# A change to a kernel

A Trainium2 kernel in raw Bass. Each change is traced through the code before it is run; then its result is given, and at the end why.

## The inputs

The reference program's inputs, by name, type and shape:

~~~text
L0_attn_x: float32 [8, 1024, 256]
L0_attn_w_down_q: float32 [128, 256]
L0_attn_w_down_kv: float32 [128, 256]
L0_attn_w_up_q: float32 [1024, 128]
L0_attn_w_up_k: float32 [1024, 128]
L0_attn_w_up_v: float32 [1024, 128]
L0_attn_w_out: float32 [256, 1024]
L0_attn_ln_scale: float32 [256]
L0_attn_ln_bias: float32 [256]
L0_ffn_gate_W: float32 [256, 8]
L0_ffn_W1: float32 [8, 256, 128]
L0_ffn_b1: float32 [8, 128]
L0_ffn_W2: float32 [8, 128, 256]
L0_ffn_b2: float32 [8, 256]
L0_ffn_Ws1: float32 [256, 128]
L0_ffn_bs1: float32 [128]
L0_ffn_Ws2: float32 [128, 256]
L0_ffn_bs2: float32 [256]
L0_ffn_route_scale: float32 []
~~~

## The kernel

This version passes the check below. Parts that the changes do not touch are left out, as marked.

~~~python
import concourse.bass as bass
from concourse import mybir
from contextlib import ExitStack
class Once:
    def __init__(self, eng):
        self.eng, self.seen = eng, {}
    def wait_ge(self, sem, value):
        if self.seen.get(sem.name, 0) < value:
            self.eng.wait_ge(sem, value)
            self.seen[sem.name] = value
class Signal:
    def __init__(self, sem, by=1, begun=0):
        self.sem, self.by, self.at, self.n = sem, by, {}, begun
    def expect(self, keys):
        for key in keys:
            self.n += self.by
            self.at[key if isinstance(key, tuple) else (key,)] = self.n
        return self
    def __call__(self, *key):
        return self.sem, self.at[key]
    def past(self, *key):
        return self.sem, self.at.get(key, 0)
class Banks:
    def __init__(self, n, uses):
        self.of = {use: i % n for i, use in enumerate(uses)}
        self.before = {use: uses[i - n] if i >= n else None for i, use in enumerate(uses)}
def macaron_kernel(nc, a, out):
    fp32, fp32r, bf16 = mybir.dt.float32, mybir.dt.float32r, mybir.dt.bfloat16
    ALU, ACT, AX = mybir.AluOpType, mybir.ActivationFunctionType, mybir.AxisListType
    NB, S, D = 8, 1024, 256
    T = S // 128
    E, H = 8, 128
    NE = E + 1
    G = 2 * E + 1
    GK = 32 + G
    GF0 = 64
    NP = 8
    GP = 2
    NPT = 6
    NAT = 4
    NH = 4
    NX = 3
    EPS = 1e-5
    SCALE = 0.125
    BIG = 3.0e38
    LAG = 3
    AHEAD = 3
    def rows(x, b):
        return x[b * S:(b + 1) * S, :].rearrange("(i p) d -> p i d", p=128)
    x1 = nc.dram_tensor("x1", [NB * S, D], fp32, kind="Internal").ap()
    x2 = nc.dram_tensor("x2", [NB * S, D], fp32, kind="Internal").ap()
    ctx = ExitStack()
    X0 = ctx.enter_context(nc.sbuf_tensor("X0", [128, T, D], fp32))
    Y0 = ctx.enter_context(nc.sbuf_tensor("Y0", [128, T, D], fp32))
    XS = ctx.enter_context(nc.sbuf_tensor("XS", [128, T, D], fp32))
    ident = ctx.enter_context(nc.sbuf_tensor("ident", [128, 128], fp32))
    lns = ctx.enter_context(nc.sbuf_tensor("lns", [128, 4], fp32))
    WD = [ctx.enter_context(nc.sbuf_tensor(x, [128, 2 * 128], fp32)) for x in ("WDq", "WDkv")]
    WU = [ctx.enter_context(nc.sbuf_tensor(x, [128, S], fp32)) for x in ("WQ", "WK")]
    gWp = ctx.enter_context(nc.sbuf_tensor("gWp", [128, 2, 128], fp32r))
    b2s = ctx.enter_context(nc.sbuf_tensor("b2s", [GK, D], fp32r))
    sel, desc = (ctx.enter_context(nc.sbuf_tensor(x, [n, E], fp32)) for x, n in (("sel", 2 * E), ("desc", 128)))
    rsc, b1 = (ctx.enter_context(nc.sbuf_tensor(x, [128, n], fp32)) for x, n in (("rsc", 1), ("b1", NE)))
    ahead = Signal(ctx.enter_context(nc.semaphore("ahead")), 16).expect(range(5))
    def once():
        return [("stats", i) for i in range(4)] + [("spread", 0), None, None] + [("norm", i) for i in range(4)]
    counts = {}
    def ffn(tag, src, dst, second, held):
        with ExitStack() as local:
            def sb(name, shape, dt):
                return local.enter_context(nc.sbuf_tensor(tag + name, shape, dt))
            def sig(name, by=1):
                before = counts.get(name)
                counts[name] = now = Signal(before.sem if before else ctx.enter_context(nc.semaphore("f" + name)), by,
                                            before.n if before else 0)
                return now
            W2h, W2l = sb("W2h", [128, NE * D], fp32r), sb("W2l", [128, NE * D], fp32r)
            W1h, W1l = sb("W1h", [128, NE, 2, H], fp32r), sb("W1l", [128, NE, 2, H], fp32r)
            gWf = sb("gWf", [128, 2 * E], fp32)
            LT = sb("LT", [2 * E, S], fp32)
            GB = [sb(f"GB{i}", [128, E, 512], fp32) for i in range(2)]
            W1f, W2f = (g[:, :, :].rearrange("p e n -> p (e n)")[:, 0:NE * 2 * H] for g in GB)
            b2f = sb("b2f", [GK, D], fp32)
            XB = [X0, XS, sb("XB2", [128, T, D], fp32)]
            XH = [sb(f"XH{i}", [128, 2, S], fp32r) for i in range(2)]
            XL = [sb(f"XL{i}", [128, 2, S], fp32r) for i in range(2)]
            ST, MV, RS = sb("ST", [128, T, 6], fp32), sb("MV", [128, T, 2], fp32), sb("RS", [128, T], fp32)
            HALF = sb("HALF", [128, T], fp32)
            EG, SC = sb("EG", [128, T * E], fp32), sb("SC", [128, T, E], fp32)
# ... lines 90 to 92 left out
            DN, WA, WB = sb("DN", [128, T], fp32), sb("WA", [128, T], fp32), sb("WB", [128, T], fp32)
            GF = sb("GF", [128, T, E], fp32)
            G2 = sb("G2", [128, T, GF0 + E], fp32r)
            GT = [sb(f"GT{i}", [GK, S], fp32r) for i in range(2)]
            GR = [sb(f"GR{i}", [GF0 + E, S], fp32) for i in range(2)]
            GD = [nc.dram_tensor(f"{tag}GD{i}", [E, S], fp32, kind="Internal").ap() for i in range(2)]
            HB = [sb(f"HB{i}", [128, 512], fp32) for i in range(NH)]
            GF32 = [sb(f"GF32{i}", [128, 512], fp32) for i in range(NH)]
            GH = [sb(f"GH{i}", [128, 512], fp32r) for i in range(NH)]
            GL = [sb(f"GL{i}", [128, 512], fp32r) for i in range(NH)]
            PO = local.enter_context(nc.psum_tensor(tag + "PO", [128, 1024], fp32))
            PS = [local.enter_context(nc.psum_tensor(f"{tag}PS{i}", [128, 512], fp32)) for i in range(2)]
            PM = [local.enter_context(nc.psum_tensor(f"{tag}PM{i}", [128, 512], fp32)) for i in range(4)]
            units = [(b, t, e) for b in range(NB) for t in range(2) for e in range(NE)]
            N = len(units)
            last_unit = {b: 18 * b + 17 for b in range(NB)}
            def prepare(b):
                normed = [s and (s[0], b, 0, s[1]) for s in once()] if b or not second else []
                picks = [("pick", b, i) for i in range(8)]
                return (normed + [None] + [("turn", b, t, c) for t in range(2) for c in range(2)] + [None]
                        + [("logit", b, t) for t in range(2)] + [None, ("choose", b)] + picks
                        + [None] * 4 + [("gates", b)])
            def after():
                again = [s and (s[0], NB, r, s[1]) for r in range(2) for s in once()]
                return [None] * (2 * LAG + 2) + [("next", 0), None, None] + again if not second else []
            order, first = [], prepare(0)
            k = first.index(("turn", 0, 1, 1)) + 1
            order += first[:k] + [("w1",)] + first[k:-1] + [("w2",)] + [("up", n) for n in range(AHEAD)]
            ready = first[-1:]
            for n in range(N + LAG):
                if n < N:
                    b, t, e = units[n]
                    if t == 0 and e == 0:
                        order += ready
                        ready = prepare(b + 1) if b + 1 < NB else after()
                    if n >= AHEAD:
                        order.append(("up", n))
                    order.append(("gate", n))
                order += ready[:1]
                ready = ready[1:]
# ... lines 133 to 139 left out
            def named(*names):
                return [step for step in order if step[0] in names]
            batches, halves = [(b,) for b in range(NB)], [(b, t) for b in range(NB) for t in range(2)]
            loaded = [sig(f"ld{i}", 16).expect([(b,) for b in range(i, NB, NX) if b or not second]) for i in range(NX)]
            stored = [sig(f"st{i}", 16).expect([(b,) for b in range(i, NB, NX)]) for i in range(NX)]
            small, firsts = sig("w0", 16).expect(range(0 if second else 6)), sig("w1", 16).expect(range(1))
            seconds = sig("w2", 16).expect(["w2"] if second else ["b2", "w2"])
            pool_w = sig("wp").expect(["half", "zeros", "one", "ones", "w2"] if second else
                                      ["half", "zero", "zeros", "one", "ones", "gate", "b2", "w2"])
            act_w = sig("wa").expect(["w1", "w2"] if second else ["gate", "w1", "b2", "w2"])
            dve_w = sig("wd").expect(["w1"])
            stats = sig("stats").expect([s[1:3] for s in named("spread")])
            means = sig("means").expect([s[1:3] for s in named("spread")])
            scales = sig("scales", 2).expect([s[1:3] for s in named("spread")])
            normed = sig("normed").expect([s[1:3] for s in named("norm") if s[3] == 3])
            turned, high, low = (sig(x).expect([s[1:] for s in named("turn")]) for x in ("turned", "high", "low"))
            logits, logit_out = sig("logits").expect(halves), sig("logito").expect(halves)
# ... lines 157 to 159 left out
            spread = [[sig(f"gb{t}{e}", 16).expect(batches) for e in range(E)] for t in range(2)]
            upped, acted = sig("up").expect(range(N)), sig("acted").expect(range(N))
            gated = sig("gated").expect([n for n in range(N) if units[n][2] < E])
            high_h, low_h, downed = sig("highh").expect(range(N)), sig("lowh").expect(range(N)), sig("down").expect(range(N))
            biased = sig("biased").expect([(b, t, i) for b, t in halves for i in range(4)])
            added = sig("added").expect([(b, t, i) for b, t in halves for i in range(2)])
            fetched, residue = sig("fetched", 16).expect(range(1)), sig("residue").expect(range(1))
            def gate_ready(n):
                return gated(n) if units[n][2] < E else acted(n)
            wide = Banks(3, [s for s in order if s[0] in ("turn", "up")])
            wides = PS + PM[3:]
            narrow = Banks(3, [u for s in named("logit", "choose", "gates")
                               for u in ([s] if s[0] != "gates" else [s + (0,), s + (1,)])])
            def freed(use):
                if use[0] == "turn":
                    return low(*use[1:])
                if use[0] == "up":
                    return acted(use[1])
                if use[0] == "logit":
                    return logit_out(*use[1:])
                if use[0] == "choose":
                    return sigm(use[1])
                return gate_out(use[1], use[2])
            def tensor(pe):
                def take(ring, use):
                    if ring.before[use]:
                        pe.wait_ge(*freed(ring.before[use]))
                    return ring.of[use]
                for step in order:
                    name = step[0]
                    if name == "turn":
                        _, b, t, c = step
                        bank = wides[take(wide, step)]
                        if b or not second:
                            pe.wait_ge(*normed(b, 0))
                        pe.wait_ge(*small.past(5))
# ... lines 196 to 199 left out
                    elif name == "logit":
# ... lines 201 to 203 left out
                        pe.wait_ge(*low(b, 1, 1))
                        pe.wait_ge(*act_w.past("gate"))
                        pe.wait_ge(*pool_w.past("gate"))
                        for c in range(2):
                            pe.eng.matmul(bank[:, :], gWp[:, c, :], XH[b % 2][:, c, sl], start=c == 0, stop=False)
                            ins = pe.eng.matmul(bank[:, :], gWp[:, c, :], XL[b % 2][:, c, sl], start=False, stop=c == 1)
                        ins.then_inc(logits.sem)
                    elif name == "choose":
# ... lines 212 to 218 left out
                    elif name == "gates":
                        _, b = step
                        for t in range(2):
# ... lines 222 to 226 left out
                            ins.then_inc(gate_t.sem)
                    elif name == "up":
                        n = step[1]
                        b, t, e = units[n]
                        sl = slice(t * 512, (t + 1) * 512)
                        bank = wides[take(wide, step)]
                        pe.wait_ge(*low(b, 1, 1))
                        pe.wait_ge(*dve_w("w1"))
                        for c in range(2):
                            pe.eng.matmul(bank[:, :], W1l[:, e, c, :], XH[b % 2][:, c, sl], start=c == 0, stop=False)
                            pe.eng.matmul(bank[:, :], W1h[:, e, c, :], XL[b % 2][:, c, sl], start=False, stop=False)
                            ins = pe.eng.matmul(bank[:, :], W1h[:, e, c, :], XH[b % 2][:, c, sl], start=False, stop=c == 1)
                        ins.then_inc(upped.sem)
                    elif name == "down":
                        n = step[1]
                        b, t, e = units[n]
                        cols = slice(e * D, (e + 1) * D)
                        pe.wait_ge(*low_h(n))
                        pe.wait_ge(*pool_w("w2"))
                        for i in range(4):
                            o, tok = PO[:, i * D:(i + 1) * D], slice(i * 128, (i + 1) * 128)
                            if n and e == 0 and i % 2 == 0:
                                before = units[n - 1]
                                pe.wait_ge(*added(before[0], before[1], i // 2))
                            pe.eng.matmul(o, GH[n % NH][:, tok], W2h[:, cols], start=e == 0 and i % 2 == 0, stop=False,
                                          skip_group_check=True)
                            pe.eng.matmul(o, GH[n % NH][:, tok], W2l[:, cols], start=False, stop=False, skip_group_check=True)
                            ins = pe.eng.matmul(o, GL[n % NH][:, tok], W2h[:, cols], start=False, stop=False,
                                                skip_group_check=True)
                        ins.then_inc(downed.sem)
                        if e == NE - 1:
                            pe.wait_ge(*gate_out(b, 1))
                            for i in range(4):
                                tok = slice(t * 512 + i * 128, t * 512 + (i + 1) * 128)
                                pe.eng.matmul(PO[:, i * D:(i + 1) * D], GT[b % 2][:, tok], b2s[:, :], start=False,
                                              stop=True, skip_group_check=True).then_inc(biased.sem)
            def scalar(act):
                if not second:
                    act.wait_ge(*small(5))
                    act.wait_ge(*pool_w("zero"))
                    act.eng.activation(gWp[:, :, 0:E], gWf[:, :].rearrange("p (c e) -> p c e", c=2), ACT.Copy).then_inc(act_w.sem)
                for step in order:
                    name = step[0]
                    if name == "w1":
                        act.wait_ge(*firsts(0))
                        act.eng.activation(W1h[:, :, :, :], W1f.rearrange("p (e c n) -> p e c n", e=NE, c=2),
                                           ACT.Copy).then_inc(act_w.sem)
                    elif name == "w2":
                        act.wait_ge(*seconds("w2"))
                        if not second:
                            act.eng.activation(b2s[:, :], b2f[:, :], ACT.Copy).then_inc(act_w.sem)
                        act.eng.activation(W2h[:, :], W2f, ACT.Copy).then_inc(act_w.sem)
                    elif name == "turn":
                        _, b, t, c = step
# ... lines 281 to 296 left out
                    elif name == "gates":
                        _, b = step
                        for t in range(2):
# ... lines 300 to 304 left out
                            act.eng.activation(GR[b % 2][GF0:, sl], bank[GF0:GF0 + E, :], ACT.Copy).then_inc(gate_out.sem)
                            act.eng.activation(GT[b % 2][:, sl], bank[0:GK, :], ACT.Copy).then_inc(gate_out.sem)
                    elif name == "up":
                        n = step[1]
                        b, t, e = units[n]
                        act.wait_ge(*upped(n))
                        if n >= NH:
                            act.wait_ge(*(gate_ready(n - NH) if e < E else low_h(n - NH)))
                        act.eng.activation((HB if e < E else GF32)[n % NH][:, :], wides[wide.of[step]][:, :], ACT.Gelu,
                                           bias=b1[:, e:e + 1]).then_inc(acted.sem)
                    elif name == "split":
                        n = step[1]
                        act.wait_ge(*gate_ready(n))
                        act.wait_ge(*downed.past(n - NH))
                        act.eng.activation(GH[n % NH][:, :], GF32[n % NH][:, :], ACT.Copy).then_inc(high_h.sem)
            def vector(dve):
                def then(ins):
                    ins.then_inc(picked.sem)
                    then.done += 1
                    dve.wait_ge(picked.sem, then.done)
                then.done = picked(0)[1] - 26
                def wide_of(x):
                    return x[:, :].unsqueeze(2).broadcast_to([128, T, E])
                descending = desc[:, :].unsqueeze(1).broadcast_to([128, T, E])
                for step in order:
                    name = step[0]
                    if name == "w1":
                        dve.wait_ge(*firsts(0))
                        dve.wait_ge(*act_w("w1"))
                        dve.eng.tensor_tensor(W1l[:, :, :, :], W1f.rearrange("p (e c n) -> p e c n", e=NE, c=2),
                                              W1h[:, :, :, :], ALU.subtract).then_inc(dve_w.sem)
                    elif name in ("stats", "spread", "norm"):
                        _, b, r, i = step
                        X = Y0 if r else X0 if b == NB else XB[b % NX]
                        if name == "stats":
                            if b == NB:
                                dve.wait_ge(*(normed(NB, 0) if r else fetched(0)))
                            else:
# ... lines 343 to 355 left out
                        else:
# ... lines 357 to 363 left out
                            for k in (2 * i, 2 * i + 1):
                                ins = dve.eng.tensor_scalar(Y0[:, k, :], X[:, k, :], MV[:, k, 0:1], RS[:, k:k + 1],
                                                            ALU.subtract, ALU.mult)
                            if i == 3:
                                ins.then_inc(normed.sem)
                    elif name == "turn":
# ... lines 370 to 372 left out
                        dve.eng.tensor_tensor(XL[b % 2][:, c, sl], wides[wide.of[step]][:, :], XH[b % 2][:, c, sl],
                                              ALU.subtract).then_inc(low.sem)
                    elif name == "pick":
                        _, b, i = step
# ... lines 377 to 383 left out
                        elif i in (1, 3):
                            scores, best = (SC, M1) if i == 1 else (S2, M2)
                            if i == 3:
                                then(dve.eng.scalar_tensor_tensor(out=S2[:, :, :], in0=O1[:, :, :], scalar=-BIG,
                                                                  in1=SC[:, :, :], op0=ALU.mult, op1=ALU.add))
                            then(dve.eng.tensor_reduce(best[:, :], scores[:, :, :], AX.X, ALU.max, negate=False))
                            then(dve.eng.tensor_tensor(EQ[:, :, :], scores[:, :, :], wide_of(best), ALU.is_equal))
                        elif i in (2, 4):
                            hot = O1 if i == 2 else O2
                            then(dve.eng.tensor_tensor(EQ[:, :, :], EQ[:, :, :], descending, ALU.mult))
                            then(dve.eng.tensor_reduce(F1[:, :], EQ[:, :, :], AX.X, ALU.max, negate=False))
                            then(dve.eng.tensor_tensor(hot[:, :, :], EQ[:, :, :], wide_of(F1), ALU.is_equal))
                        elif i == 5:
# ... lines 397 to 404 left out
                        else:
                            dve.wait_ge(*pool_w("ones"))
                            then(dve.eng.tensor_copy(G2[:, :, 0:E], GF[:, :, :]))
                            dve.eng.tensor_copy(G2[:, :, 32:32 + E], GF[:, :, :]).then_inc(picked.sem)
                            dve.eng.tensor_copy(G2[:, :, GF0:].bitcast(fp32), GF[:, :, :]).then_inc(picked.sem)
                            dve.eng.tensor_tensor(G2[:, :, E:2 * E], GF[:, :, :], G2[:, :, 0:E], ALU.subtract).then_inc(picked.sem)
                            dve.eng.tensor_tensor(G2[:, :, 32 + E:32 + 2 * E], GF[:, :, :], G2[:, :, 0:E],
                                                  ALU.subtract).then_inc(picked.sem)
                            then.done += 4
                            assert then.done == picked(b)[1]
                    elif name == "gate":
                        n = step[1]
                        b, t, e = units[n]
                        if e < E:
                            dve.wait_ge(*acted(n))
                            dve.wait_ge(*spread[t][e](b))
                            dve.wait_ge(*low_h.past(n - NH))
                            dve.eng.tensor_tensor(GF32[n % NH][:, :], HB[n % NH][:, :], GB[t][:, e, :],
                                                  ALU.mult).then_inc(gated.sem)
                    elif name == "down":
                        n = step[1]
                        b, t, e = units[n]
                        if e == NE - 1:
                            for i in range(2):
                                x = XB[b % NX][:, 4 * t + 2 * i:4 * t + 2 * i + 2, :]
                                o = PO[:, 2 * i * D:(2 * i + 2) * D].rearrange("p (i d) -> p i d", d=D)
                                dve.wait_ge(*biased(b, t, 2 * i + 1))
                                dve.eng.scalar_tensor_tensor(out=x, in0=o, scalar=0.5, in1=x, op0=ALU.mult,
                                                             op1=ALU.add).then_inc(added.sem)
            def gpsimd(pool):
                pool.eng.memset(HALF[:, :], -0.5).then_inc(pool_w.sem)
                pool.wait_ge(*pool_w("half"))
                if not second:
                    pool.eng.memset(gWp[:, :, :].bitcast(fp32), 0.0).then_inc(pool_w.sem)
                pool.eng.memset(G2[:, :, :].bitcast(fp32), 0.0).then_inc(pool_w.sem)
                pool.wait_ge(*pool_w("zeros"))
                for i in (G - 1, GK - 1):
                    pool.eng.memset(G2[:, :, i:i + 1].bitcast(fp32), 1.0).then_inc(pool_w.sem)
                if not second:
                    pool.wait_ge(*small(5))
                    pool.wait_ge(*act_w("gate"))
                    pool.eng.tensor_tensor(gWp[:, :, E:2 * E], gWf[:, :].rearrange("p (c e) -> p c e", c=2), gWp[:, :, 0:E],
                                           ALU.subtract).then_inc(pool_w.sem)
                for step in order:
                    name = step[0]
                    if name == "spread":
                        _, b, r, _ = step
                        pool.wait_ge(*means(b, r))
                        pool.eng.tensor_scalar(RS[:, :], MV[:, :, 1], EPS, None, ALU.add).then_inc(scales.sem)
                        pool.wait_ge(scales.sem, scales(b, r)[1] - 1)
                        pool.eng.tensor_tensor(RS[:, :], RS[:, :], HALF[:, :], ALU.pow).then_inc(scales.sem)
                    elif name == "w2":
                        pool.wait_ge(*act_w("w2"))
                        pool.wait_ge(*seconds("w2"))
                        if not second:
                            pool.eng.tensor_tensor(b2s[32:GK, :], b2f[32:GK, :], b2s[32:GK, :], ALU.subtract).then_inc(pool_w.sem)
                            pool.wait_ge(*pool_w("b2"))
                        pool.eng.tensor_tensor(W2l[:, :], W2f, W2h[:, :], ALU.subtract).then_inc(pool_w.sem)
                        pool.wait_ge(*pool_w("w2"))
                    elif name == "split":
                        n = step[1]
                        pool.wait_ge(*high_h(n))
                        pool.wait_ge(*downed.past(n - NH))
                        pool.eng.tensor_tensor(GL[n % NH][:, :], GF32[n % NH][:, :], GH[n % NH][:, :],
                                               ALU.subtract).then_inc(low_h.sem)
            def sync(sp):
                def load(b):
                    sp.wait_ge(*stored[b % NX].past(b - NX))
                    sp.eng.dma_start(XB[b % NX][:, :, :], rows(src, b)).then_inc(loaded[b % NX].sem, 16)
                if not second:
                    load(0)
                    for x, name in ((ident, "ident"), (gWf, "gate"), (sel, "sel"), (rsc, "rs"), (desc, "desc"), (b1, "b1")):
                        sp.eng.dma_start(x[:, :], a[name]).then_inc(small.sem, 16)
                sp.eng.dma_start(W1f, a["W1"]).then_inc(firsts.sem, 16)
                if not second:
                    sp.eng.dma_start(b2f[:, :], a["b2"]).then_inc(seconds.sem, 16)
                sp.eng.dma_start(W2f, a["W2"]).then_inc(seconds.sem, 16)
                for sem, count in held:
                    sp.wait_ge(sem, count)
                for b in range(1, NX):
                    load(b)
                for step in order:
                    name = step[0]
                    if name == "gates":
                        _, b = step
                        for t in range(2):
                            sl = slice(t * 512, (t + 1) * 512)
                            if b == 0:
                                sp.wait_ge(*(pool_w("w2") if t else dve_w("w1")))
                            sp.wait_ge(gate_out.sem, gate_out(b, t)[1] - 1)
                            for e in range(E):
                                sp.wait_ge(*spread[t][e].past(b - 2))
                            sp.eng.dma_start(GD[b % 2][:, sl], GR[b % 2][GF0:GF0 + E, sl]).then_inc(landed[t].sem, 16)
                        for t in range(2):
                            sl = slice(t * 512, (t + 1) * 512)
                            sp.wait_ge(*landed[t](b))
                            for e in range(E):
                                if b:
                                    sp.wait_ge(*gated(18 * (b - 1) + 9 * t + e))
                                line = GD[b % 2][e:e + 1, sl].broadcast_to([128, 512])
                                sp.eng.dma_start(GB[t][:, e, :], line).then_inc(spread[t][e].sem, 16)
                    elif name == "down":
                        b, t, e = units[step[1]]
                        if t == 1 and e == NE - 1:
                            sp.wait_ge(*added(b, 1, 1))
                            sp.eng.dma_start(rows(dst, b), XB[b % NX][:, :, :]).then_inc(stored[b % NX].sem, 16)
                            if b + NX < NB:
                                load(b + NX)
                    elif name == "next":
                        for x, source in ((lns, "ln"), (WD[0], "wdq"), (WD[1], "wdkv"), (WU[0], "wq"), (WU[1], "wk")):
# ... lines 515 to 517 left out
                        sp.eng.dma_start(X0[:, :, :], rows(dst, 0)).then_inc(fetched.sem, 16)
                for b in range(NB - NX, NB - 1 if not second else NB):
                    sp.wait_ge(*stored[b % NX](b))
            launch(tensor, scalar, vector, gpsimd, sync)
# ... lines 522 to 525 left out
            def _(eng):
                tensor(Once(eng))
            @block.scalar
            def _(eng):
                scalar(Once(eng))
            @block.vector
            def _(eng):
                vector(Once(eng))
            @block.gpsimd
            def _(eng):
                gpsimd(Once(eng))
            @block.sync
            def _(eng):
                sync(Once(eng))
    def attention(src, dst, held):
        with ExitStack() as local:
            def sb(name, shape, dt):
                return local.enter_context(nc.sbuf_tensor("at" + name, shape, dt))
            def sig(name, by=1):
                return Signal(ctx.enter_context(nc.semaphore("at" + name)), by)
            WV, WO = sb("WV", [128, S], fp32), sb("WO", [128, NP * D], fp32)
            COS, SIN = sb("COS", [128, S], fp32), sb("SIN", [128, S], fp32)
            ones = sb("ones", [128, 64], fp32)
            XB, Y = [X0, XS], Y0
            ST, MV, RS = sb("ST", [128, T, 6], fp32), sb("MV", [128, T, 2], fp32), sb("RS", [128, T], fp32)
            HALF, NG = sb("HALF", [128, T], fp32), sb("NG", [128, T], fp32)
            A, B = sb("A", [128, 2 * T], fp32), sb("B", [128, 2 * T], fp32)
            C = [[sb(f"CQ{i}", [128, S], fp32), sb(f"CKV{i}", [128, S], fp32)] for i in range(2)]
            HT = sb("HT", [128, 2, 512], fp32)
            U = sb("U", [128, 2, S], fp32)
            R = [sb(f"R{i}", [128, 512], fp32) for i in range(2)]
            VT = [sb(f"VT{i}", [128, 512], fp32) for i in range(2)]
            QH, QL, KH, KL = ([sb(f"{x}{i}", [128, S], fp32r) for i in range(2)] for x in ("QH", "QL", "KH", "KL"))
            SH = [sb(f"SH{t}", [128, 2, 512], fp32) for t in range(2)]
            V = [sb(f"V{i}", [128, T, 128], fp32) for i in range(2)]
            PT = [sb(f"PT{i}", [128, 2, 512], fp32) for i in range(NPT)]
            R, VT = R + [PT[1][:, h, :] for h in range(2)], VT + [PT[2][:, h, :] for h in range(2)]
            ACC = [sb(f"ACC{i}", [128, 2, 512], fp32) for i in range(3)]
            RSUM, RQ = [sb(f"RSUM{i}", [128, S], fp32) for i in range(2)], sb("RQ", [128, 2, 16], fp32)
            RI = sb("RI", [128, 16], fp32)
            RD = [nc.dram_tensor(f"atRD{i}", [2, S], fp32, kind="Internal").ap() for i in range(2)]
            AT = sb("AT", [128, NAT, S], fp32)
            NM = sb("NM", [128, 2, 2, 4, 2], fp32)
            MC, ML = sb("MC", [128, 2, 2, 4], fp32), [sb(f"ML{t}", [8, 128], fp32) for t in range(2)]
            MD = [nc.dram_tensor(f"atMD{i}", [2, 2 * 512], fp32, kind="Internal").ap() for i in range(2)]
            PO = local.enter_context(nc.psum_tensor("atPO", [128, 512], fp32))
            PS = [local.enter_context(nc.psum_tensor(f"atPS{i}", [128, 2, 512], fp32)) for i in range(3)]
            OT = local.enter_context(nc.psum_tensor("atOT", [128, 512], fp32))
            HI = [slice(0, 64), slice(64, 128)]
            NN = NB * NP
            PER = 8
            begin, early, late, end = ((0, 0), {}), ((0, 1), {}), ((1, 0), {}), ((1, 1), {})
            def at(table, m, period, *steps):
                (tick, _), steps_of = table
                steps_of.setdefault(2 * (PER * (m - 1) + period) + tick, []).extend(steps)
            TURNS = [(-21, late), (-20, late), (-17, early), (-17, late), (-9, early), (-9, late), (-8, early), (-8, late)]
# ... lines 582 to 629 left out
            def tile(name, x):
                n, r = divmod(x, 2 * T)
                return [(name, n, r // T, r % T)] if 0 <= n < NN else []
            def most_of(x):
                n, r = divmod(x + 14, 2 * T)
                return [("most", n, r // 2, r % 2)] if 0 <= n < NN else []
            def gathers(attends):
                return [("gather",) + s[1:] for s in attends if s[3] % 4 and s[1:3] + (s[3] // 4,) != (NN - 1, 1, 1)]
            def others_of(x):
                return [step for (tick, _), table in (begin, early, late, end) if tick == x % 2 for step in table.pop(x, [])]
            order, held = [], []
            for x in range(-42, 2 * PER * (NN + 4), 3):
# ... lines 642 to 648 left out
                order += tile("fill", x + 3) + others_of(x + 1) + tile("fill", x + 4) + now + gathers(now) + others_of(x + 2)
            assert not any(table for _, table in (begin, early, late, end))
            def events(*names):
                return [step[1:] for step in order if step[0] in names]
            def filler(n, t, j):
                x = (2 * n + t) * T + j
                return 2 if x % 3 == 2 else x % 2
            SEQ = {(0, 0): 0, (1, 0): 1, (1, 1): 2, (0, 1): 3}
            def swap_of(n, i, t):
                at_ = SEQ[i, t]
                before = [x for x, y in SEQ.items() if y == (at_ - 2) % 4][0]
                if n == 0:
                    return at_, None
                if n == 1 and at_ < 2:
                    return at_, (0, *[x for x, y in SEQ.items() if y == at_][0])
                return at_ % 2, (n, *before) if at_ >= 2 else (n - 1, *before)
# ... lines 665 to 696 left out
            def group(n):
                return n - n % GP + GP - 1
            def acc(n, t, half):
                return (2 * (2 * n + t) + half) % 3
            def summed_before(n, t, half):
                use = 2 * (2 * n + t) + half - 3
                return summed.past(use // 4, use // 2 % 2)
            def earlier(n, t, j, by):
                k = (2 * n + t) * T + j - by
                return (k // T // 2, k // T % 2, k % T) if k >= 0 else None
# ... lines 707 to 714 left out
            def place(use):
                return room.get(use, OT[:, :])
            def buffer(b, t):
                return PT[0] if (b, t) == (0, 1) else HT
            FREED = {"turn": hidden, "latent": latent_out, "raise": cosine, "value": value_out,
# ... lines 720 to 722 left out
            def tensor(pe):
                def free(use):
                    before = other_before.get(use)
                    if before:
                        pe.wait_ge(*FREED[before[0]](*before[1:]))
                def take(use):
                    before = ring.before[use]
                    if before:
                        pe.wait_ge(*(grown if before[0] == "score" else most_out)(*before[1:]))
                    else:
                        for i in (2 * ring.of[use] + 6, 2 * ring.of[use] + 7):
                            pe.wait_ge(*FREED[first[i][0]](*first[i][1:]))
                    return PS[ring.of[use]]
                for step in order:
# ... lines 737 to 860 left out
            def scalar(act):
                for step in order:
                    name = step[0]
                    if name == "norm":
                        _, b, k = step
                        X = X0 if b == NB else XB[b % 2]
# ... lines 867 to 926 left out
            def vector(dve):
                for step in order:
                    name = step[0]
                    if name == "stats":
                        _, b, i = step
                        X = X0 if b == NB else XB[b % 2]
# ... lines 933 to 962 left out
                    elif name == "qlow":
                        _, n = step
                        dve.wait_ge(*high(n, 0))
                        dve.wait_ge(*score.past(n - 2, 1, T - 1))
                        dve.eng.tensor_tensor(QL[n % 2][:, :], U[:, 0, :], QH[n % 2][:, :], ALU.subtract).then_inc(qlow.sem)
                    elif name == "most":
                        _, n, q, t = step
# ... lines 970 to 978 left out
                    elif name == "minus":
                        _, n, t = step
                        dve.wait_ge(*most_out(n, 4 * t + 3, 1))
                        dve.wait_ge(*row.past(n - 1, t))
                        dve.eng.tensor_reduce(MC[:, t, :, :], NM[:, t, :, :, :], AX.X, ALU.min, negate=False).then_inc(minus.sem)
                    elif name == "sum" and step[1] == NN - 1:
                        _, n, t = step
# ... lines 986 to 992 left out
                    elif name == "inverse":
# ... lines 994 to 996 left out
                        dve.eng.tensor_reduce(RI[:, :], RQ[:, :, :].rearrange("p h i -> p i h"), AX.X, ALU.add,
                                              negate=False).then_inc(inverse.sem)
                        dve.wait_ge(inverse.sem, inverse(n)[1] - 1)
                        dve.eng.reciprocal(RI[:, :], RI[:, :]).then_inc(inverse.sem)
# ... lines 1001 to 1010 left out
            def gpsimd(pool):
                pool.eng.memset(HALF[:, :], -0.5).then_inc(made.sem)
                pool.eng.memset(ones[:, :], 1.0).then_inc(made.sem)
                pool.wait_ge(*made(1))
                for step in order:
# ... lines 1016 to 1020 left out
                        def then(k, ins):
                            ins.then_inc(scales.sem)
                            pool.wait_ge(*scales(b, k))
# ... lines 1024 to 1040 left out
                    elif name == "rotate":
# ... lines 1042 to 1045 left out
                        pool.wait_ge(*cosine(n, i, t))
                        pool.eng.tensor_tensor(U[:, i, sl], U[:, i, sl], VT[k][:, :], ALU.subtract).then_inc(rotated.sem)
                    elif name == "divide":
                        _, n, t = step
# ... lines 1050 to 1053 left out
                    elif name == "klow":
                        _, n = step
                        pool.wait_ge(*high(n, 1))
                        pool.wait_ge(*score.past(n - 2, 1, T - 1))
                        pool.eng.tensor_tensor(KL[n % 2][:, :], U[:, 1, :], KH[n % 2][:, :], ALU.subtract).then_inc(klow.sem)
                    elif name == "gather":
                        _, n, t, j = step
# ... lines 1061 to 1068 left out
            def sync(sp):
                def load(b, u):
                    some = slice(2 * u, 2 * u + 2)
                    sp.wait_ge(*stored[u].past(b - 2))
                    sp.eng.dma_start(XB[b % 2][:, some, :], rows(src, b)[:, some, :]).then_inc(loaded[u].sem, 16)
# ... lines 1074 to 1081 left out
                for step in order:
# ... lines 1083 to 1103 left out
                    elif name == "invert":
# ... lines 1105 to 1107 left out
                        for h in range(2):
                            for half in range(2):
                                row_ = 64 * h + 32 * half
                                line = RSUM[n % 2][row_:row_ + 1, :].rearrange("o (p i) -> o p i", i=16)
                                sp.eng.dma_start(RQ[HI[h], half, :], line).then_inc(columns.sem, 16)
                    elif name == "inverse":
                        _, n = step
# ... lines 1115 to 1141 left out
def _tables(np):
    inv = 1.0 / 10000.0 ** (np.arange(0, 64, 2, dtype=np.float32) / 64)
    freqs = np.outer(np.arange(1024, dtype=np.float32), inv)
    cos = np.concatenate([np.cos(freqs), np.cos(freqs)], -1)[:, ::2]
    sin = np.concatenate([np.sin(freqs), np.sin(freqs)], -1)[:, ::2]
    dim = np.arange(128) % 64 // 2
    sign = np.where(np.arange(128) % 2 == 0, -1.0, 1.0).astype(np.float32)
    return cos[:, dim].T.astype(np.float32), (sin[:, dim].T * sign[:, None]).astype(np.float32)
def kernel(**inputs):
# ... lines 1151 to 1159 left out
    def chunks(w):
        return w.reshape(-1, 128, w.shape[1]).transpose(1, 0, 2).reshape(128, -1)
    w1 = np.concatenate([f["W1"], f["Ws1"][None]])
    w2 = np.concatenate([f["W2"], f["Ws2"][None]])
    b2 = np.concatenate([f["b2"], f["b2"], f["bs2"][None]])
# ... lines 1165 to 1188 left out
    for name, x in arrays.items():
        x = np.ascontiguousarray(x)
        maps["in_" + name] = x
        args[name] = nc.dram_tensor("in_" + name, x.shape, _mybir.dt.from_np(x.dtype), kind="ExternalInput").ap()
    out = nc.dram_tensor("out_0", (8192, 256), _mybir.dt.float32, kind="ExternalOutput").ap()
# ... lines 1194 to 1197 left out
~~~

## The check

Each version is built for the chip and then run in the instruction-level simulator with its race detector on. The run must end, and the outputs must be finite and agree with the reference within bounds. A version can fail by a data race, a semaphore race, a deadlock, NaN or inf, wrong values, a read of memory that it has not written, or a refusal by the build. The simulator fills memory that was never written with NaN and refuses most reads of bytes that still belong to an earlier tile. The race detector takes semaphore waits and drains, with what follows from them, as order. Queue order serves between TensorE's matmuls and transposes, except in the row-tile case below; on another engine it does not order a compute instruction's write after an earlier compute instruction's read, whatever the distance. It also counts as data races, when nothing orders them, two engines on one PSUM bank and 32-partition quadrant, reads included; two matmuls from different row tiles of one tiling mode into one bank and quadrant; and two Pool instructions in which different Q7 cores both read or both write the same 16 partitions, the cores being counted from each operand's start partition. A wait on an engine's compute instruction covers its earlier compute instructions. Most reads of SBUF or PSUM bytes last written under another tensor's name are refused, padding included.

## Change 1, to the kernel above

~~~diff
--- before.py
+++ after.py
@@ -103,7 +103,8 @@
             PO = local.enter_context(nc.psum_tensor(tag + "PO", [128, 1024], fp32))
             PS = [local.enter_context(nc.psum_tensor(f"{tag}PS{i}", [128, 512], fp32)) for i in range(2)]
             PM = [local.enter_context(nc.psum_tensor(f"{tag}PM{i}", [128, 512], fp32)) for i in range(4)]
-            units = [(b, t, e) for b in range(NB) for t in range(2) for e in range(NE)]
+            experts = [E] + list(range(E))
+            units = [(b, t, e) for b in range(NB) for t in range(2) for e in experts]
             N = len(units)
             last_unit = {b: 18 * b + 17 for b in range(NB)}
             def prepare(b):
@@ -117,12 +118,16 @@
                 return [None] * (2 * LAG + 2) + [("next", 0), None, None] + again if not second else []
             order, first = [], prepare(0)
             k = first.index(("turn", 0, 1, 1)) + 1
-            order += first[:k] + [("w1",)] + first[k:-1] + [("w2",)] + [("up", n) for n in range(AHEAD)]
+            if second:
+                order += first[:k] + [("w1h",), ("w1",)] + first[k:-1] + [("w2",)]
+            else:
+                order += [("w1h",)] + first[:k] + [("w1",), ("w2",)] + first[k:-1]
+            order += [("up", n) for n in range(AHEAD)]
             ready = first[-1:]
             for n in range(N + LAG):
                 if n < N:
                     b, t, e = units[n]
-                    if t == 0 and e == 0:
+                    if t == 0 and e == E:
                         order += ready
                         ready = prepare(b + 1) if b + 1 < NB else after()
                     if n >= AHEAD:
@@ -144,10 +149,10 @@
             stored = [sig(f"st{i}", 16).expect([(b,) for b in range(i, NB, NX)]) for i in range(NX)]
             small, firsts = sig("w0", 16).expect(range(0 if second else 6)), sig("w1", 16).expect(range(1))
             seconds = sig("w2", 16).expect(["w2"] if second else ["b2", "w2"])
-            pool_w = sig("wp").expect(["half", "zeros", "one", "ones", "w2"] if second else
-                                      ["half", "zero", "zeros", "one", "ones", "gate", "b2", "w2"])
+            pool_w = sig("wp").expect(["half", "zeros", "one", "ones"] if second else
+                                      ["half", "zero", "zeros", "one", "ones", "gate", "b2"])
             act_w = sig("wa").expect(["w1", "w2"] if second else ["gate", "w1", "b2", "w2"])
-            dve_w = sig("wd").expect(["w1"])
+            dve_w = sig("wd").expect(["w1", "w2"])
             stats = sig("stats").expect([s[1:3] for s in named("spread")])
             means = sig("means").expect([s[1:3] for s in named("spread")])
             scales = sig("scales", 2).expect([s[1:3] for s in named("spread")])
@@ -242,20 +247,21 @@
                         b, t, e = units[n]
                         cols = slice(e * D, (e + 1) * D)
                         pe.wait_ge(*low_h(n))
-                        pe.wait_ge(*pool_w("w2"))
+                        pe.wait_ge(*dve_w("w2"))
                         for i in range(4):
                             o, tok = PO[:, i * D:(i + 1) * D], slice(i * 128, (i + 1) * 128)
-                            if n and e == 0 and i % 2 == 0:
+                            if n and e == E and i % 2 == 0:
                                 before = units[n - 1]
                                 pe.wait_ge(*added(before[0], before[1], i // 2))
-                            pe.eng.matmul(o, GH[n % NH][:, tok], W2h[:, cols], start=e == 0 and i % 2 == 0, stop=False,
+                            pe.eng.matmul(o, GH[n % NH][:, tok], W2h[:, cols], start=e == E and i % 2 == 0, stop=False,
                                           skip_group_check=True)
                             pe.eng.matmul(o, GH[n % NH][:, tok], W2l[:, cols], start=False, stop=False, skip_group_check=True)
                             ins = pe.eng.matmul(o, GL[n % NH][:, tok], W2h[:, cols], start=False, stop=False,
                                                 skip_group_check=True)
                         ins.then_inc(downed.sem)
-                        if e == NE - 1:
+                        if e == experts[-1]:
                             pe.wait_ge(*gate_out(b, 1))
+                            pe.wait_ge(*pool_w.past("b2"))
                             for i in range(4):
                                 tok = slice(t * 512 + i * 128, t * 512 + (i + 1) * 128)
                                 pe.eng.matmul(PO[:, i * D:(i + 1) * D], GT[b % 2][:, tok], b2s[:, :], start=False,
@@ -267,7 +273,7 @@
                     act.eng.activation(gWp[:, :, 0:E], gWf[:, :].rearrange("p (c e) -> p c e", c=2), ACT.Copy).then_inc(act_w.sem)
                 for step in order:
                     name = step[0]
-                    if name == "w1":
+                    if name == "w1h":
                         act.wait_ge(*firsts(0))
                         act.eng.activation(W1h[:, :, :, :], W1f.rearrange("p (e c n) -> p e c n", e=NE, c=2),
                                            ACT.Copy).then_inc(act_w.sem)
@@ -333,6 +339,10 @@
                         dve.wait_ge(*act_w("w1"))
                         dve.eng.tensor_tensor(W1l[:, :, :, :], W1f.rearrange("p (e c n) -> p e c n", e=NE, c=2),
                                               W1h[:, :, :, :], ALU.subtract).then_inc(dve_w.sem)
+                    elif name == "w2":
+                        dve.wait_ge(*seconds("w2"))
+                        dve.wait_ge(*act_w("w2"))
+                        dve.eng.tensor_tensor(W2l[:, :], W2f, W2h[:, :], ALU.subtract).then_inc(dve_w.sem)
                     elif name in ("stats", "spread", "norm"):
                         _, b, r, i = step
                         X = Y0 if r else X0 if b == NB else XB[b % NX]
@@ -424,7 +434,7 @@
                     elif name == "down":
                         n = step[1]
                         b, t, e = units[n]
-                        if e == NE - 1:
+                        if e == experts[-1]:
                             for i in range(2):
                                 x = XB[b % NX][:, 4 * t + 2 * i:4 * t + 2 * i + 2, :]
                                 o = PO[:, 2 * i * D:(2 * i + 2) * D].rearrange("p (i d) -> p i d", d=D)
@@ -453,14 +463,11 @@
                         pool.eng.tensor_scalar(RS[:, :], MV[:, :, 1], EPS, None, ALU.add).then_inc(scales.sem)
                         pool.wait_ge(scales.sem, scales(b, r)[1] - 1)
                         pool.eng.tensor_tensor(RS[:, :], RS[:, :], HALF[:, :], ALU.pow).then_inc(scales.sem)
-                    elif name == "w2":
-                        pool.wait_ge(*act_w("w2"))
+                    elif name == "w2" and not second:
+                        pool.wait_ge(*act_w("b2"))
                         pool.wait_ge(*seconds("w2"))
-                        if not second:
-                            pool.eng.tensor_tensor(b2s[32:GK, :], b2f[32:GK, :], b2s[32:GK, :], ALU.subtract).then_inc(pool_w.sem)
-                            pool.wait_ge(*pool_w("b2"))
-                        pool.eng.tensor_tensor(W2l[:, :], W2f, W2h[:, :], ALU.subtract).then_inc(pool_w.sem)
-                        pool.wait_ge(*pool_w("w2"))
+                        pool.eng.tensor_tensor(b2s[32:GK, :], b2f[32:GK, :], b2s[32:GK, :], ALU.subtract).then_inc(pool_w.sem)
+                        pool.wait_ge(*pool_w("b2"))
                     elif name == "split":
                         n = step[1]
                         pool.wait_ge(*high_h(n))
@@ -490,7 +497,7 @@
                         for t in range(2):
                             sl = slice(t * 512, (t + 1) * 512)
                             if b == 0:
-                                sp.wait_ge(*(pool_w("w2") if t else dve_w("w1")))
+                                sp.wait_ge(*dve_w("w2" if t else "w1"))
                             sp.wait_ge(gate_out.sem, gate_out(b, t)[1] - 1)
                             for e in range(E):
                                 sp.wait_ge(*spread[t][e].past(b - 2))
@@ -500,12 +507,12 @@
                             sp.wait_ge(*landed[t](b))
                             for e in range(E):
                                 if b:
-                                    sp.wait_ge(*gated(18 * (b - 1) + 9 * t + e))
+                                    sp.wait_ge(*gated(18 * (b - 1) + 9 * t + experts.index(e)))
                                 line = GD[b % 2][e:e + 1, sl].broadcast_to([128, 512])
                                 sp.eng.dma_start(GB[t][:, e, :], line).then_inc(spread[t][e].sem, 16)
                     elif name == "down":
                         b, t, e = units[step[1]]
-                        if t == 1 and e == NE - 1:
+                        if t == 1 and e == experts[-1]:
                             sp.wait_ge(*added(b, 1, 1))
                             sp.eng.dma_start(rows(dst, b), XB[b % NX][:, :, :]).then_inc(stored[b % NX].sem, 16)
                             if b + NX < NB:
~~~

### Trace

1. The hunks in order:
 - `experts = [E] + list(range(E))`: the unit order becomes e = 8, 0..7 within each (b, t).
 - Prologue: a new step `("w1h",)`. In the first ffn `w1` and `w2` both follow the first four turns; in the second, `w1h` sits just before `w1`. The block-start test becomes `e == E`.
 - Semaphores: `wp` loses its `w2` key, `wd` gains one.
 - PE down: waits `dve_w("w2")`; start flag and `added` wait keyed on e == E; bias matmuls on `experts[-1]` with a new `pool_w.past("b2")`.
 - Scalar: W1h is written at `w1h`.
 - Vector: W2l is written at `w2`; the final add into XB is at `experts[-1]`.
 - Pool: W2l work removed; b2s correction kept for the first ffn.
 - Sync: GB guard on `dve_w`; `gated` index through `experts.index(e)`; store at `experts[-1]`.

2. Do the `wp` increments match the new keys? First ffn: HALF 1, gWp zero 2, G2 zeros 3, two ones 4 and 5, gate 6, b2 7, against seven keys. Second ffn: half, zeros, one, ones are four increments against four keys, 8..11. `sig` carries n = 7 over, so it agrees.

3. Do `wa` increments keep key order? First ffn keys are gate 1, w1 2, b2 3, w2 4. Act issues the gate copy, then W1h at `w1h`, then b2s and W2h at `w2`: 1, 2, 3, 4. Second ffn: w1 5, w2 6, with `w1h` ahead of `w2`. No printed Act branch still answers to `w1`. For `wd`: W1l 1, W2l 2, then 3 and 4; vector meets `w1` before `w2` in both orders.

4. Can the moved prologue deadlock? Act blocks first on `firsts(0)`, and sync issues that DMA before any `held` wait, as it does the `seconds` DMAs. Act then reaches its turns; vector at `w1` needs wa 2, already issued; at `w2` it needs wa 4, issued by Act after turns that depend on the small DMAs and on earlier norm and turn work. Pool at `w2` needs wa 3. In the first ffn, logit, choose and pick work comes later and none of the above needs it. No cycle closes in the printed lines.

5. Is the new vector W2l instruction legal and ordered? W2f is the first 9*256 = 2304 columns of GB1, W2h and W2l are [128, 2304], all in SBUF at partition 0. The dtypes match the W1l subtraction already on this engine. W2f's DMA is covered by `seconds("w2")` (32 in the first ffn, both DMAs), and W2h by `act_w("w2")`. Neighbours write W1l and pick scratch, disjoint from W2l. PE's `dve_w("w2")` brings W2l and, through vector's wait, W2h.

6. Could the spread DMA overwrite W2f or W1f too early? For b = 0 sync waits wd 1 then wd 2 in the first t loop, before any GB write of the second loop. wd 1 follows Act's and vector's reads of W1f; wd 2 follows both engines' reads of W2f. Pool no longer reads W2f, so the lost pool wait protected nothing else there.

7. What did the removed waits otherwise cover? PE's `pool_w("w2")` also gave b2s. `pool_w.past("b2")` now stands before the bias matmuls; Pool reached it after `act_w("b2")`, so rows 0..31 from Act and 32..48 from Pool are both ordered. Pool's read of b2f follows `seconds("w2")`. In the second ffn `past` returns 0 and `Once` emits nothing; b2s is not rewritten there, and PE has already waited on it in the first. The G2 memsets reach PE through vector's `pool_w("ones")` and `picked` (PE's gates waits partly left out).

8. Unit numbers: n = 18b + 9t + experts.index(e). n = 0 is e = 8, n = 1 is e = 0, n = 8 is e = 7, n = 9 is e = 8 again, n = 143 is e = 7. `last_unit[b]` stays 18b+17. For b = 1, t = 0, e = 0, sync waits gated(1), the reader of GB0[:, 0]; for t = 1, e = 7 it waits gated(17). Every key asked for has e < 8, so none is missing from `gated`, and the values rise as e does.

9. Is the HB/GF32 ring still sound with the shared expert at position 0? n = 0 writes GF32[0] directly. up(4), e = 3, writes HB[0], waiting acted(0). gate(4) writes GF32[0] after low_h(0), which follows Act's and Pool's reads. up(9), e = 8, writes GF32[1] after low_h(5), which covers both readers of unit 5. up(13) writes HB[1] waiting only acted(9); HB[1]'s last reader was gate(5), and Act already waited low_h(5) at up(9), which implies gated(5). In the middle, up(72) behaves as up(9) with low_h(68), and up(135), the last shared one, with low_h(131). The exact slot of `split` in the order is left out; the distance of 4 units is the same one used when the shared expert was at position 8.

10. PSUM accumulation: PO spans two banks, i = 0, 1 in one and 2, 3 in the other. For n = 9, before i = 0 PE waits added(0, 0, 0), before i = 2 added(0, 0, 1), each the vector read of that bank. Start is set at i = 0 and i = 2 only; the Trainium skill's PSUM page says it clears the bank's bits, so i = 1 and 3 first overwrite, then accumulate. Experts 0..7 add with start False, and the bias follows on e = 7. Should any e == 0 test survive, it would clear the sum mid-group; none survives in the printed lines.

11. Do weights still pair with units? W1, W2 and b1 are indexed by e, with shared weights concatenated last at index 8; GB is read by e only for e < 8. Only the fp32 summation order changes, a rounding-level difference.

12. Ends of a batch: vector's `biased(b, t, 2i+1)` waits fire at e = 7, which is where PE issues them, and sync's store at t = 1, e = 7 waits added(b, 1, 1). The key sets of `biased` and `added` are independent of e. The block-start test fires at n = 18b, so the wide and narrow bank rings keep their sequence; w1h, w1 and w2 are in neither.

13. Weighing: counts, guards and index mapping all agree. The riskiest new access is vector reading W2f in GB1 while the spread DMAs will reuse it; `sp.wait_ge(*dve_w("w2" if t else "w1"))` closes it. Next is the b2s read, closed by `pe.wait_ge(*pool_w.past("b2"))`. Remaining doubt lies in left-out lines (parts of scalar, sync, tensor, and the order tail). The forecast is that the version passes.

Verdict before the run: it passes the check (chance of passing: 91 in 100).

### Result

The version passed the check. It also gave the right result on a Trainium2 chip.

## Why change 1 passed

A near version failed with a data race:

~~~text
RaceCondition: Serialization hazard (Pool instruction with Q7 core 0 reading SBUF partitions 32-47 then Pool instruction with Q7 core 2 reading SBUF partitions 32-47): the earlier instruction is Pool instruction #14 and engine Pool is only synchronized with Pool instructions through #13 when the current instruction issues; two Q7 cores both reading, or both writing, the same 16 SBUF partitions at the same time can corrupt data and hang the Pool engine (seen on trn2 hardware). Make the Pool engine wait for the earlier instruction's completion before it issues the current one.
Earlier instruction:
[cut]
~~~

From that version to this one:

~~~diff
--- before.py
+++ after.py
@@ -468,4 +468,5 @@
                         pool.wait_ge(*seconds("w2"))
                         pool.eng.tensor_tensor(b2s[32:GK, :], b2f[32:GK, :], b2s[32:GK, :], ALU.subtract).then_inc(pool_w.sem)
+                        pool.wait_ge(*pool_w("b2"))
                     elif name == "split":
                         n = step[1]
~~~

The easiest place to break is Pool's `w2` branch. The operands of `b2s[32:GK, :]` start at partition 32. By the settled rule that Q7 cores count from the operand's start partition, core 0 reads partitions 32-47 there. A later Pool instruction whose operands start at partition 0 gives those partitions to core 2.

The near version differs only in lacking `pool.wait_ge(*pool_w("b2"))`. Its message names exactly "Q7 core 0 reading SBUF partitions 32-47 then" core 2 reading them, with the earlier instruction as Pool instruction #14 and Pool synchronized only through #13. That earlier instruction is the `b2s` subtraction, whose completion the missing wait covers. The later one is likely the next full-width one, a `split` subtraction or the next batch's `spread`; the message is cut before naming it.

Nothing else supplies the wait in time: `high_h` passes through Act and does not depend on `b2`, and PE's `pool_w.past("b2")` comes only at `experts[-1]`. In the kernel before the change the same wait stood ahead of the `W2l` subtraction on Pool. With that work moved to vector, the wait must stay for whichever Pool instruction comes next. The rule comes from the message and the check's text.

The trace in hindsight. The forecast was right, but the decisive risk was not tested. Step 7 asked what the removed waits covered and traced the `b2s` data to PE. It never asked which Q7 cores the partition-32 operands use, nor what the retained `pool.wait_ge(*pool_w("b2"))` does for the next Pool instruction. Step 13 then ranked the `W2f` and `b2s` reads highest.

One detail of step 4 is false. Act does not block first on `firsts(0)`: in the first ffn it waits `small(5)` and `pool_w("zero")` before the loop, and in the second its turns stand ahead of `w1h`. The conclusion that no cycle closes is unharmed, since those waits rest on DMAs and memsets that are issued without Act, or on earlier norm and turn work. The recounts agree: seven and four `wp` keys, 2304 columns, gated(1) and gated(17), the ring waits at 9, 72 and 135.

Step 9 rested on the left-out slot of `split`, step 7 partly on the left-out PE gates lines, and step 13 named the left-out order tail. The pass settles these doubts for the simulator, and the chip run gave the right result.

To carry over. When work moves off Pool, check each remaining Pool instruction whose operands start at a partition other than 0: count its Q7 cores from that start and find the wait or explicit drain that covers it before the next Pool instruction in which another core reads the same 16 partitions that it reads, or writes the same 16 that it writes.
